# A change to a kernel

A Trainium2 kernel in raw Bass. Each change is traced through the code before it is run; then its result is given, and at the end why.

## The inputs

From the reference program:

~~~python
kernel_name = 'mk_decoder_preln_d2_seqx_r4_7da46f'
~~~

The reference program's inputs, by name, type and shape:

~~~text
x: float32 [2, 1024, 256]
ctx_1024: float32 [2, 154, 256]
mask_BxSxS2_bk1: bool [2, 1024, 154]
L0_attn_Wq: float32 [256, 512]
L0_attn_Wk: float32 [256, 1024]
L0_attn_Wv: float32 [256, 512]
L0_attn_Wb: float32 [256, 8]
L0_attn_Wa: float32 [256, 4]
L0_attn_Wg: float32 [256, 256]
L0_attn_Wo: float32 [256, 256]
L0_attn_A_log: float32 [4]
L0_attn_dt_bias: float32 [4]
L0_attn_wq_conv: float32 [512, 4]
L0_attn_wk_conv: float32 [1024, 4]
L0_attn_wv_conv: float32 [512, 4]
L0_attn_o_norm_weight: float32 [64]
L0_xattn_Wq: float32 [1024, 256]
L0_xattn_bq: float32 [1024]
L0_xattn_Wkv: float32 [2048, 256]
L0_xattn_bkv: float32 [2048]
L0_xattn_Wo: float32 [256, 1024]
L0_xattn_bo: float32 [256]
L0_ffn_Wg: float32 [256, 8]
L0_ffn_W1: float32 [8, 256, 1024]
L0_ffn_b1: float32 [8, 1024]
L0_ffn_W2: float32 [8, 1024, 256]
L0_ffn_b2: float32 [8, 256]
L1_attn_Wqkv: float32 [768, 256]
L1_attn_Wproj: float32 [256, 256]
L1_attn_bproj: float32 [256]
L1_xattn_Wq: float32 [256, 256]
L1_xattn_bq: float32 [256]
L1_xattn_Wk: float32 [256, 256]
L1_xattn_bk: float32 [256]
L1_xattn_Wv: float32 [256, 256]
L1_xattn_bv: float32 [256]
L1_xattn_Wo: float32 [256, 256]
L1_xattn_bo: float32 [256]
L1_ffn_gate_w: float32 [32, 256]
L1_ffn_gate_bias: float32 [32]
L1_ffn_expert_gate: float32 [32, 128, 256]
L1_ffn_expert_up: float32 [32, 128, 256]
L1_ffn_expert_down: float32 [32, 256, 128]
L1_ffn_shared_gate: float32 [256, 256]
L1_ffn_shared_up: float32 [256, 256]
L1_ffn_shared_down: float32 [256, 256]
~~~

## The kernel

This version passes the check below. Parts that the changes do not touch are left out, as marked.

~~~python
from contextlib import ExitStack
import numpy as np
import concourse.bass as bass
from concourse import mybir
F32 = mybir.dt.float32
F32R = mybir.dt.float32r
BF16 = mybir.dt.bfloat16
I32 = mybir.dt.int32
U8 = mybir.dt.uint8
ALU = mybir.AluOpType
ACT = mybir.ActivationFunctionType
AX = mybir.AxisListType.X
P = 128
B, T, D = 2, 1024, 256
NT = B * T // P
TB = T // P
KD = D // P
S2 = 154
HALF = S2 // 2
EPS = 1e-5
NEG = -1e30
H, DK, DV, NH, KSZ = 4, 128, 64, 2, 4
R = P // B
CT = R // NH
NC = T // CT
NB = 8
BT_ = T // NB
CB = BT_ // CT
NCH = (H * DK + NH * H * DK + NH * H * DV) // P
LEVELS = [1, 2, 4, 8, 16, 32]
XH, XD = 16, 64
NE0, FF, CAP = 8, 1024, 512
DIGIT = 3
AH, AD, WIN = 16, 16, 128
NE1, TOPK, NG, TOPG, FI, RSCALE = 32, 8, 4, 2, 128, 2.5
NSH = 2
# ... lines 37 to 80 left out
    def __init__(self, sem):
        self.sem, self.n, self.at = sem, 0, {}
    def mark(self, *step):
        self.n += 1
        self.at[step] = self.n
class Bank:
    def __init__(self, ap, filled, emptied):
        self.ap, self.filled, self.emptied, self.n, self.at = ap, filled, emptied, 0, {}
    def turn(self, *step):
        self.n += 1
        self.at[step] = self.n
class Engine:
    def __init__(self, e, own):
        self.e, self.own, self.n, self.known = e, own, 0, {}
    def wait_ge(self, sem, value):
        if value > self.known.get(id(sem), 0):
            self.e.wait_ge(sem, value)
            self.known[id(sem)] = value
    def step(self, instruction):
        self.n += 1
        instruction.then_inc(self.own, 1)
    def settle(self):
        self.wait_ge(self.own, self.n)
def bc(ap, n):
    return ap.unsqueeze(len(ap.shape)).broadcast_to(list(ap.shape) + [n])
def program(nc, a, out, stages="ABCDEF"):
    _, at, _, _ = constant_arrays()
    with ExitStack() as ctx:
        def sem(name):
            return ctx.enter_context(nc.semaphore(name))
        def sb(name, shape, dt=F32, ctx=ctx):
            return ctx.enter_context(nc.sbuf_tensor(name, shape, dt))
        banks = [Bank(ctx.enter_context(nc.psum_tensor(f"bank{i}", [P, 512], F32))[:, :],
                      sem(f"bank{i}_filled"), sem(f"bank{i}_emptied")) for i in range(8)]
        own = {k: sem(f"{k}_steps") for k in ("pe", "dve", "act", "pool", "sp")}
        X = sb("X", [P, NT, D])
# ... lines 117 to 126 left out
        XT = sb("XT", [P, KD, B * T], ctx=before_f)
# ... lines 128 to 137 left out
        def load_constants(y):
            for i in range(4):
                tiles = slice(i * NT // 4, (i + 1) * NT // 4)
                y.e.dma_start(X[:, tiles, :], a["x"].rearrange("b (t p) d -> p (b t) d", p=P)[:, tiles, :]).then_inc(x_in[i], 16)
            y.e.dma_start(wide[:, :], a["wide"]).then_inc(const_in, 16)
            y.e.dma_start(small[:, :], a["small"]).then_inc(const_in, 16)
            y.e.dma_start(masks[:].rearrange("p a b c -> p (a b c)"), a["masks"]).then_inc(const_in, 16)
        def weight_view(name, w, lo, part=P):
            k, n = a[name].shape[0] // part, a[name].shape[1]
            return w[0:part, lo:lo + k * n].rearrange("p (k n) -> p k n", k=k), lo + k * n
        def by_rows(name, part=P):
            return a[name].rearrange("(k p) n -> p k n", p=part)
        def on_all(name):
            n = a[name].shape[0]
            return a[name].rearrange("(o n) -> o n", o=1).broadcast_to([P, n])
        def fence(e, k):
            if k == stages[0]:
                e.wait_ge(const_in, 48)
                for q in x_in:
                    e.wait_ge(q, 16)
            elif k == "D" and "C" in stages:
                e.wait_ge(x_back, 16 * (NT // 2))
            else:
                for done, value in x_done[stages[stages.index(k) - 1]]:
                    e.wait_ge(done, value)
        def newton(v, var, r, t):
            v.step(v.e.tensor_tensor(t, r, r, ALU.mult)); v.settle()
            v.step(v.e.tensor_tensor(t, t, var, ALU.mult)); v.settle()
            v.step(v.e.tensor_scalar(t, t, -0.5, 1.5, ALU.mult, ALU.add)); v.settle()
            return v.e.tensor_tensor(r, r, t, ALU.mult)
        def plan_norm(k):
            for c in (ln_var, ln_exp, ln_rstd):
                c.mark(k)
# ... lines 171 to 183 left out
        def norm_statistics_act(s, k):
            s.wait_ge(ln_var.sem, ln_var.at[k,])
            s.step(s.e.activation(rs[:, 2, :], rs[:, 0, :], ACT.Ln)); s.settle()
            s.e.activation(rs[:, 1, :], rs[:, 2, :], ACT.Exp, scale=-0.5).then_inc(ln_exp.sem, 1)
        def normalize_dve(v, k, n2, bank, turns=range(NT // 2)):
            i = turns.index(n2)
            if i > 1:
                v.wait_ge(bank(turns[i - 2]).filled, bank(turns[i - 2]).at[k, "ln", turns[i - 2]])
            for m in range(2):
                n = 2 * n2 + m
                last = v.e.tensor_scalar(xn[:, i % 2, m, :], X[:, n, :], mv[:, n, 0:1], rs[:, 1, n:n + 1],
                                         ALU.subtract, ALU.mult)
            last.then_inc(xn_ready.sem, 1)
        def normalize_pe(t, k, n2, b, turns=range(NT // 2)):
            t.wait_ge(const_in, 48)
            t.wait_ge(xn_ready.sem, xn_ready.at[k, n2])
            t.wait_ge(b.emptied, b.at[k, "ln", n2] - 1)
            for m in range(2):
                for c in range(KD):
                    i = t.e.transpose(b.ap[:, (c * 2 + m) * P:(c * 2 + m + 1) * P],
                                      xn[:, turns.index(n2) % 2, m, c * P:(c + 1) * P], ident)
            i.then_inc(b.filled, 1)
        def normalize_act(s, k, n2, b):
            s.wait_ge(b.filled, b.at[k, "ln", n2])
            s.e.activation(XT[:, :, n2 * 2 * P:(n2 + 1) * 2 * P], b.ap.rearrange("p (k c) -> p k c", k=KD),
                           ACT.Copy).then_inc(b.emptied, 1)
        def stage_a(sx):
# ... lines 211 to 216 left out
            def place(home, *shape):
                w, first = spare[home]
                n = int(np.prod(shape))
                spare[home][1] += n
                assert first + n <= 8192, (home, first + n)
                letters = "abcdef"[:len(shape)]
                return w[:, first:first + n].rearrange(f"p ({' '.join(letters)}) -> p {' '.join(letters)}",
                                                       **dict(zip(letters, shape)))
# ... lines 225 to 233 left out
            KQ = [place("wb", CB, H, B * (R + CT)), t_("KQ1", [P, CB, H, B * (R + CT)])]
# ... lines 235 to 238 left out
            E = [t_(f"E{i}", [P, CB, H, R]) for i in range(2)]
# ... lines 240 to 256 left out
            osq = t_("osq", [P, H, DV])
            ssq, ors, ort = (t_(n, [P, 2, H]) for n in ("ssq", "ors", "ort"))
            gt = t_("gt", [P, 2, H, DV])
            OT = t_("OT", [P, KD, B, 2 * R])
            CP = NC // 2
# ... lines 262 to 267 left out
            decays = nc.dram_tensor("decays", [NC * H, B, R], F32).ap()
            grown = nc.dram_tensor("grown", [NC * H, B * (R + CT)], F32).ap()
            LV = len(LEVELS)
# ... lines 271 to 273 left out
            def acc_of(n, c):
                i = tiles.index(c)
                return acc[:, turns.index((n, i)) % 3] if (n, i) in turns else first_acc[:, i % 11]
            def before_in_acc(n, c):
                i = tiles.index(c)
                if (n, i) in turns:
                    k = turns.index((n, i)) - 3
                    return (turns[k][0], tiles[turns[k][1]]) if k >= 0 else None
                return (n, tiles[i - 11]) if i >= 11 else None
# ... lines 283 to 303 left out
            def conv_of(t):
                n, q = (t + 7) // 4, (t + 7) % 4
                return [(n, i) for i in tiles[4 * q:4 * q + 4]] if 1 <= n < NB else []
# ... lines 307 to 310 left out
            for t in range(-2, NC + 3):
                C, A_, B_ = t, t + 1, t + 2
# ... lines 313 to 648 left out
            def vector(v):
# ... lines 650 to 653 left out
                for s in order:
# ... lines 655 to 657 left out
                    elif what == "conv":
                        _, n, c = s
                        A_ = acc_of(n, c)
# ... lines 661 to 698 left out
                    elif what == "small":
                        n = s[1]
                        cs = slice(n * CB, (n + 1) * CB)
                        C = cn[:, n % 2]
# ... lines 703 to 723 left out
                        v.wait_ge(coef_ready.sem, coef_ready.at[c // CB,])
                        if c > 2:
                            emptied(v, "ks", c - 3)
                        v.e.tensor_tensor(vp[c % 3], heads(b.ap), bc(svs[c // CB % 2][:, c % CB, :], DV), ALU.mult).then_inc(b.emptied, 1)
                    elif what == "kq":
                        c = s[1]
                        n, cc = c // CB, c % CB
                        v.wait_ge(e_ready.sem, e_ready.at[n,])
                        filled(v, *s)
                        v.e.tensor_tensor(nt[c % 2], heads(b.ap), E[n % 2][:, cc], ALU.mult)
                        v.e.tensor_tensor(btm[c % 3][:], heads(b.ap[:, H * R:], CT),
                                          E[n % 2][:, cc].rearrange("p h (t i) -> p h i t", i=NH)[:, :, 1, :],
                                          ALU.mult).then_inc(b.emptied, 1)
                        emptied(v, *s)
                    elif what == "xi":
                        c = s[1]
                        mask = lambda w: masks[:, 0, w, :].unsqueeze(1).broadcast_to([P, H, R])
                        v.wait_ge(x_start.sem, x_start.at[c,])
                        v.e.copy_predicated(xx[c % 2][:, 1], mask(1), nt[c % 2])
                        filled(v, *s)
                        v.e.copy_predicated(xx[c % 2][:, 0], mask(0), heads(b.ap)).then_inc(b.emptied, 1)
                    elif what == "X":
                        _, c, l = s
                        filled(v, *s)
                        if l < LV - 1:
                            i = v.e.copy_predicated(xx[c % 2], masks[:, l].unsqueeze(2).broadcast_to([P, 2, H, R]),
                                                    b.ap.rearrange("p (w h r) -> p w h r", w=2, h=H))
                        else:
                            i = v.e.copy_predicated(xx[c % 2][:, 1], masks[:, l, 1, :].unsqueeze(1).broadcast_to([P, H, R]),
                                                    heads(b.ap[:, H * R:]))
                        i.then_inc(b.emptied, 1)
                    elif what == "ks":
                        c = s[1]
                        emptied(v, "vt", c)
                        filled(v, *s)
                        v.e.tensor_tensor(wr[:], heads(b.ap), vp[c % 3], ALU.subtract).then_inc(b.emptied, 1)
                    elif what == "u":
                        c = s[1]
                        filled(v, *s)
                        v.e.tensor_tensor(ud[:], heads(b.ap), bc(kdc[c // CB % 3][:, c % CB, :], DV), ALU.mult).then_inc(ud_ready.sem, 1)
                    elif what == "su":
                        c = s[1]
                        v.wait_ge(sd_ready.sem, sd_ready.at[c,])
                        for bb in range(B):
                            v.wait_ge(banks[5 + bb].filled, turn(5 + bb, "su", c))
                            v.e.tensor_tensor(S[:, bb], Sd[:, bb], heads(banks[5 + bb].ap), ALU.add).then_inc(banks[5 + bb].emptied, 1)
                    elif what == "var":
                        n = s[1]
                        for pr in range(2):
                            v.wait_ge(banks[7].emptied, turn(7, "o", 2 * n + pr))
                            oc = Oc[:, (2 * n + pr) % 4]
                            v.settle()
                            v.step(v.e.tensor_tensor(osq[:], oc, oc, ALU.mult)); v.settle()
                            v.step(v.e.reduce_sum(ssq[:, pr, :], osq[:], AX))
                        v.settle()
                        emptied(v, "qn", n)
                        v.e.scalar_tensor_tensor(ssq[:], ssq[:], 1.0 / DV, qe[n % 3][:], ALU.mult, ALU.add).then_inc(o_var.sem, 1)
                        v.wait_ge(o_exp.sem, o_exp.at[n,])
                        newton(v, ssq[:], ors[:], ort[:]).then_inc(o_root.sem, 1)
                        v.wait_ge(o_root.sem, o_root.at[n,])
                    elif what == "weigh":
                        p = s[1]
                        v.wait_ge(gated.sem, gated.at[p,])
                        v.step(v.e.tensor_tensor(gt[:, p % 2], gt[:, p % 2], Oc[:, p % 4], ALU.mult)); v.settle()
                        v.e.tensor_tensor(gt[:, p % 2], gt[:, p % 2], bc(ors[:, p % 2, :], DV), ALU.mult).then_inc(weighed.sem, 1)
                    elif what == "out":
                        n = s[1]
                        xs = X[:].rearrange("p (b n) d -> p b n d", b=B)[:, :, n, :]
                        filled(v, *s)
                        v.e.tensor_tensor(xs, xs, b.ap.rearrange("p (b d) -> p b d", b=B), ALU.add).then_inc(b.emptied, 1)
            def scalar(c):
                norm_statistics_act(c, "A")
                fence(c, "A")
                for s in order:
                    what, b = s[0], at.get(s)
                    if what == "ln":
                        normalize_act(c, "A", s[1], b)
                    elif what == "conv":
                        _, n, j = s
                        c.wait_ge(w_in, 128)
                        c.wait_ge(history.sem, history.at[n, j] if n else 1)
                        if before_in_acc(n, j):
                            c.wait_ge(silu_done.sem, silu_done.at[before_in_acc(n, j)])
                        filled(c, *s)
                        new = b.ap[:, 0:B * BT_].rearrange("p (b t) -> p b t", b=B)
                        c.e.activation(praw[:, j, :, KSZ - 1:], new, ACT.Copy)
                        c.e.activation(acc_of(n, j), new, ACT.Copy, scale=convw[:, j, KSZ - 1:KSZ]).then_inc(b.emptied, 1)
                    elif what == "silu":
                        _, n, j = s
                        acc_ = acc_of(n, j).rearrange("p b (c t) -> p c b t", c=CB)
                        if j < H:
                            dst = KQ[n % 2][:, :, j, B * R:].rearrange("p c (b t) -> p c b t", b=B)
                        elif j < H + NH * H:
                            dst = KQ[n % 2][:, :, (j - H) % H, 0:B * R].rearrange("p c (b t i) -> p c b t i", b=B, i=NH)[:, :, :, :, (j - H) // H]
                        else:
                            q = j - H - NH * H
                            dst = Vv[n % 2][:, q % 2].rearrange("p c b (t i) -> p c b t i", i=NH)[:, :, :, :, q // 2]
                        if n > 1 and j >= 3 * H:
                            filled(c, "vt", CB * (n - 1) - 1)
                        elif n > 1:
                            filled(c, "kq", CB * (n - 1) - 1)
                            c.wait_ge(grown_ready.sem, grown_ready.at[n - 2, CB - 1])
                            c.wait_ge(q_squared.sem, q_squared.at[n - 2,])
                        c.wait_ge(conv_done.sem, conv_done.at[n, j])
                        for bb in range(B):
                            i = c.e.activation(dst[:, :, bb, :], acc_[:, :, bb, :], ACT.Silu)
                        i.then_inc(silu_done.sem, 1)
                    elif what == "gates" and s[1] == 0:
                        beta = z[:, :, 0:2 * H]
                        c.wait_ge(gate_dve.sem, gate_dve.at[0,])
                        c.step(c.e.activation(za, za, ACT.Exp, scale=-1.0))
                        c.step(c.e.activation(beta, beta, ACT.Exp, scale=-1.0))
                        c.step(c.e.activation(alog[:, :], alog[:, :], ACT.Exp)); c.settle()
                        c.e.activation(za, za, ACT.Ln, bias=1.0).then_inc(gate_act.sem, 1)
                    elif what == "gates" and s[1] == 2:
                        b6 = banks[6]
                        c.wait_ge(gate_dve.sem, gate_dve.at[2,])
                        for bb in range(B):
                            i = c.e.activation(GCe[:, :, bb, :].rearrange("p (c e) h -> p e c h", e=2),
                                               b6.ap[:, bb * P:(bb + 1) * P].rearrange("p (e c h) -> p e c h", e=2, h=H), ACT.Exp)
                        i.then_inc(b6.emptied, 1)
                        c.wait_ge(b6.emptied, turn(6, "gates", 1))
                        c.e.activation(eKd[:], eKd[:], ACT.Exp).then_inc(gate_act.sem, 1)
                    elif what == "rows":
                        filled(c, *s)
                        gr = b.ap[:, 0:P].rearrange("p (b r) -> p b r", b=B)
                        c.e.activation(eGT[:, 0:B * R], b.ap[:, 0:P], ACT.Exp)
                        c.e.activation(eGT[:, B * R:].rearrange("p (b t) -> p b t", b=B),
                                       gr.rearrange("p b (t i) -> p b i t", i=NH)[:, :, 0, :], ACT.Exp)
                        c.e.activation(GT[:, :, :], gr, ACT.Copy).then_inc(b.emptied, 1)
                    elif what == "kt":
                        _, n, cc = s
                        if n > 1:
                            filled(c, "su", CB * (n - 2) + cc)
                        filled(c, *s)
                        c.e.activation(kn[n % 2][:, cc], heads(b.ap, DK), ACT.Copy).then_inc(b.emptied, 1)
                    elif what == "sq":
                        _, n, cc = s
                        emptied(c, "kt", n, cc)
                        if n:
                            c.wait_ge(coef_ready.sem, coef_ready.at[n - 1,])
                        for h in range(H):
                            i = c.e.activation(junk[:, h, :], kn[n % 2][:, cc, h, :], ACT.Square, accum_out=kss[:, cc, h:h + 1])
                        i.then_inc(squared.sem, 1)
                    elif what == "small":
                        n = s[1]
                        c.wait_ge(root_in.sem, root_in.at[n,])
                        c.step(c.e.activation(rt[:], kss[:], ACT.Ln)); c.settle()
                        c.e.activation(rk[:], rt[:], ACT.Exp, scale=-0.5).then_inc(root_exp.sem, 1)
                    elif what == "edge":
                        n = s[1]
                        c.wait_ge(shifted.sem, shifted.at[n,])
                        c.e.activation(E[n % 2][:], E[n % 2][:], ACT.Exp).then_inc(decayed.sem, 1)
                    elif what == "Y":
                        _, ch, l = s
                        filled(c, *s)
                        c.e.activation(y_[ch % 2], heads(b.ap), ACT.Copy).then_inc(b.emptied, 1)
                    elif what == "u":
                        ch = s[1]
                        c.wait_ge(ud_ready.sem, ud_ready.at[ch,])
                        c.e.activation(ut[ch % 2][:], heads(b.ap), ACT.Copy).then_inc(b.emptied, 1)
                    elif what == "o2" and s[1] % 2:
                        p = s[1] // 2
                        if p > 3:
                            c.wait_ge(weighed.sem, weighed.at[p - 4,])
                        c.wait_ge(banks[7].filled, turn(7, "o", p))
                        c.e.activation(Oc[:, p % 4], heads(banks[7].ap), ACT.Copy).then_inc(banks[7].emptied, 1)
                    elif what == "var":
                        n = s[1]
                        c.wait_ge(o_var.sem, o_var.at[n,])
                        c.step(c.e.activation(ort[:], ssq[:], ACT.Ln)); c.settle()
                        c.e.activation(ors[:], ort[:], ACT.Exp, scale=-0.5).then_inc(o_exp.sem, 1)
                    elif what == "gate":
                        p = s[1]
                        if p > 1:
                            filled(c, "ot", p - 2)
                        filled(c, *s)
                        c.e.activation(flat(gt[:, p % 2]), b.ap[:, 0:D], ACT.Silu).then_inc(b.emptied, 1)
                    elif what == "ot":
                        p = s[1]
                        if p > 1:
                            filled(c, "out", p // 2 - 1)
                        filled(c, *s)
                        c.e.activation(OT[:, :, :, p % 2 * R:(p % 2 + 1) * R], b.ap[:, 0:2 * P].rearrange("p (k b t) -> p k b t", k=KD, b=B),
                                       ACT.Copy).then_inc(b.emptied, 1)
            def gpsimd(g_):
                g_.e.memset(S[:, :, :, :], 0.0)
                g_.e.memset(praw[:, :, :, 0:KSZ - 1], 0.0).then_inc(history.sem, 1)
                g_.wait_ge(w_in, 128)
                rows = lambda x: x.rearrange("p c h r -> p (c h) r")
                for s in order:
                    what = s[0]
                    if what == "conv" and s[1]:
                        _, n, c = s
                        g_.wait_ge(conv_done.sem, conv_done.at[n - 1, c])
                        g_.e.tensor_copy(praw[:, c, :, 0:KSZ - 1], praw[:, c, :, BT_:BT_ + KSZ - 1]).then_inc(history.sem, 1)
                    elif what == "edge":
                        n = s[1]
                        e_ = rows(E[n % 2][:])
                        cs = slice(n * CB, (n + 1) * CB)
                        g_.wait_ge(decays_in[n % 2], 32 * (n // 2 + 1))
                        g_.step(g_.e.tensor_tensor(e_, e_, bc(G[:, cs, :].rearrange("p c h -> p (c h)"), R), ALU.subtract)); g_.settle()
                        g_.e.tensor_tensor(e_, e_, const("after").unsqueeze(1).broadcast_to([P, CB * H, R]),
                                           ALU.add).then_inc(shifted.sem, 1)
                    elif what == "decay":
                        n = s[1]
                        e_ = rows(E[n % 2][:])
                        g_.wait_ge(decayed.sem, decayed.at[n,])
                        g_.wait_ge(coef_ready.sem, coef_ready.at[n,])
                        g_.e.tensor_tensor(e_, e_, bc(cn[:, n % 2].rearrange("p c h -> p (c h)"), R), ALU.mult).then_inc(e_ready.sem, 1)
                    elif what == "grow":
                        _, n, cc = s
                        view = lambda x: x[:, cc].rearrange("p h r -> p (h r)")
                        g_.wait_ge(grown_in[n % 2], 16 * (n // 2 + 1))
                        g_.wait_ge(silu_done.sem, silu_done.at[n, H - 1])
                        g_.e.tensor_tensor(view(KQg[n % 2]), view(KQg[n % 2]), view(KQ[n % 2]),
                                           ALU.mult).then_inc(grown_ready.sem, 1)
                    elif what == "qs":
                        n = s[1]
                        g_.wait_ge(silu_done.sem, silu_done.at[n, H - 1])
                        if n:
                            filled(g_, "qn", n - 1)
                        for cc in range(CB):
                            q = KQ[n % 2][:, cc, :, B * R:].rearrange("p h (b t) -> p h b t", b=B)
                            i = g_.e.tensor_tensor(qsq[:, cc // 2, :, :, cc % 2 * CT:(cc % 2 + 1) * CT], q, q, ALU.mult)
                        i.then_inc(q_squared.sem, 1)
                    elif what == "xi":
                        c = s[1]
                        if c > 1:
                            filled(g_, "u", c - 2)
                        g_.e.tensor_copy(xx[c % 2].rearrange("p w h r -> p (w h) r"),
                                         block.unsqueeze(1).broadcast_to([P, 2 * H, R])).then_inc(x_start.sem, 1)
                    elif what == "ks":
                        c = s[1]
                        g_.wait_ge(gate_act.sem, gate_act.at[2,])
                        if c:
                            g_.wait_ge(banks[5].emptied, turn(5, "su", c - 1))
                            emptied(g_, "su", c - 1)
                        else:
                            g_.wait_ge(history.sem, 1)
                        g_.e.tensor_tensor(Sd[:].rearrange("p b h d -> p (b h) d"), S[:].rearrange("p b h d -> p (b h) d"),
                                           bc(GCe[:, c].rearrange("p b h -> p (b h)"), DV), ALU.mult).then_inc(sd_ready.sem, 1)
                    elif what == "gate":
                        p = s[1]
                        emptied(g_, *s)
                        g_.e.tensor_tensor(gt[:, p % 2], gt[:, p % 2], onw[:, :].unsqueeze(1).broadcast_to([P, H, DV]),
                                           ALU.mult).then_inc(gated.sem, 1)
            return tensor, vector, scalar, gpsimd, sync
        def stage_b(sx):
            t_ = lambda name, shape, dt=F32: sb("b_" + name, shape, dt, ctx=sx)
            MT, QB, NPB, LAG = XH * XD // P, 2 * P, 6, 3
            U = NT * XH // 2
            ctxT = t_("ctx", [P, KD, B * S2])
            bq, bk = t_("bq", [P, MT]), t_("bk", [P, MT])
            bv, bo = t_("bv", [P, XH * XD]), t_("bo", [P, D])
            wk, lo = weight_view("b_wk", wb, 0)
            wv, lo = weight_view("b_wv", wb, lo)
            wq, lo = weight_view("b_wq", wb, lo)
            wo, lo = weight_view("b_wo", wb, lo)
            KT = t_("KT", [P, MT, B * S2])
            V = t_("V", [HALF, B, 2, XH, XD + 1])
            Q = [t_(f"Q{i}", [P, MT, QB]) for i in range(2)]
            Pm = [t_(f"P{i}", [P, 2, S2]) for i in range(NPB)]
            PT = [t_(f"PT{i}", [HALF, 2, 2, P]) for i in range(NPB)]
            mx, rec = t_("mx", [P, NPB, 2]), t_("rec", [P, 4, 4])
            AO = [t_(f"AO{i}", [P, XH, XD]) for i in range(2)]
            AOT = [t_(f"AOT{i}", [P, MT, P]) for i in range(2)]
            k_in, v_in, q_in = sem("b_keys_in"), sem("b_values_in"), weights_in["B"]
            v_ones, bq_scaled = sem("b_v_ones"), sem("b_bq_scaled")
            max_ready = Count(sem("b_max_ready"))
            unit = lambda u: (u // 8, u % 8 // 2, u % 2)
            order = [("key", m) for m in range(MT)]
            for n2 in range(NT // 2):
                order += [("ln", n2), ("value", n2 // 4, n2 // 2 % 2, n2 % 2)]
            order += [("query", 0, m) for m in range(MT)]
            for u in range(U + 2 * LAG + 6):
                n2, j = u // 16, u % 16
                if u < U:
                    order += [("score", u)]
                    if j % 2 and n2 + 1 < NT // 2:
                        order += [("query", n2 + 1, j // 2)]
                if 0 <= u - LAG < U:
                    order += [("turn", u - LAG)]
                if 0 <= u - 2 * LAG < U:
                    order += [("mix", u - 2 * LAG)]
                w = u - 2 * LAG - 8
                if w >= 0 and w % 8 < 2 and w // 8 < NT:
                    order += [("across", w // 8, w % 8)]
                if w >= 0 and w % 8 == 3 and w // 8 < NT:
                    order += [("out", w // 8)]
            w = U - 8
            order += [s for s in [("across", NT - 1, 0), ("across", NT - 1, 1), ("out", NT - 1)] if s not in order]
            misc = 0
            at = {}
            plan_norm("B")
            for s in order:
                k = ("B",) + s
                what = s[0]
                if what == "key":
                    i = s[1] % 6
                elif what == "score":
                    i = s[1] % 2
                    max_ready.mark(s[1])
                elif what == "turn":
                    i = 2 + s[1] % 2
                elif what == "mix":
                    i = 4 + s[1] // 2 % 2
                else:
                    i = 6 + misc % 2
                    misc += 1
                if what == "ln":
                    xn_ready.mark("B", s[1])
                if what != "mix" or s[1] % 2:
                    banks[i].turn(*k)
                at[s] = banks[i]
            x_done["B"] = [(banks[i].emptied, banks[i].n) for i in (6, 7)]
            filled = lambda e, *s: e.wait_ge(at[s].filled, at[s].at[("B",) + s])
            emptied = lambda e, *s: e.wait_ge(at[s].emptied, at[s].at[("B",) + s])
            free = lambda e, *s: e.wait_ge(at[s].emptied, at[s].at[("B",) + s] - 1)
            ln_bank = lambda n2: at["ln", n2]
            rows = lambda par: slice(par * XD, (par + 1) * XD)
            def sync(y):
                fence(y, "B")
                y.e.dma_start(wk, by_rows("b_wk")).then_inc(k_in, 16)
                y.e.dma_start(ctxT[:, :, :], a["ctxT"].rearrange("(k p) n -> p k n", p=P)).then_inc(k_in, 16)
                y.e.dma_start(bk[:, :], a["b_bk"]).then_inc(k_in, 16)
                y.e.dma_start(wv, by_rows("b_wv")).then_inc(v_in, 16)
                y.e.dma_start(bv[:, :], on_all("b_bv")).then_inc(v_in, 16)
                y.e.dma_start(wq, by_rows("b_wq")).then_inc(q_in, 16)
                y.e.dma_start(bq[:, :], a["b_bq"]).then_inc(q_in, 16)
                y.e.dma_start(wo, by_rows("b_wo")).then_inc(q_in, 16)
                y.e.dma_start(bo[:, :], on_all("b_bo")).then_inc(q_in, 16)
            def tensor(t):
                fence(t, "B")
                for s in order:
                    what, b = s[0], at[s]
                    if what == "key":
                        m = s[1]
                        t.wait_ge(k_in, 48)
                        free(t, *s)
                        for j in range(KD):
                            i = t.e.matmul(b.ap[:, 0:B * S2], wk[:, j, m * P:(m + 1) * P], ctxT[:, j, :], start=j == 0,
                                           stop=j == KD - 1, skip_group_check=True)
                        i.then_inc(b.filled, 1)
                    elif what == "ln":
                        normalize_pe(t, "B", s[1], b)
                    elif what == "value":
                        _, bb, hf, n = s
                        first = bb * S2 + hf * HALF
                        t.wait_ge(v_in, 32)
                        free(t, *s)
                        for j in range(KD):
                            i = t.e.matmul(b.ap[0:HALF, :], ctxT[:, j, first:first + HALF], wv[:, j, n * 512:(n + 1) * 512],
                                           start=j == 0, stop=j == KD - 1, skip_group_check=True)
                        i.then_inc(b.filled, 1)
                    elif what == "query":
                        _, n2, m = s
                        t.wait_ge(q_in, 64)
                        emptied(t, "ln", n2)
                        free(t, *s)
                        for j in range(KD):
                            i = t.e.matmul(b.ap[:, 0:QB], wq[:, j, m * P:(m + 1) * P], XT[:, j, n2 * QB:(n2 + 1) * QB],
                                           start=j == 0, stop=j == KD - 1, skip_group_check=True)
                        i.then_inc(b.filled, 1)
                    elif what == "score":
                        n, g4, par = unit(s[1])
                        bb, r = n // TB, rows(par)
                        emptied(t, "query", n // 2, MT - 2)
                        emptied(t, "query", n // 2, MT - 1)
                        for m in range(MT - 6, MT):
                            emptied(t, "key", m)
                        free(t, *s)
                        for j in range(2):
                            m = g4 * 2 + j
                            i = t.e.matmul(b.ap[:, j * S2:(j + 1) * S2], Q[n // 2 % 2][r, m, n % 2 * P:(n % 2 + 1) * P],
                                           KT[r, m, bb * S2:(bb + 1) * S2], start=True, stop=True, tile_position=(par * XD, 0),
                                           skip_group_check=True)
                        i.then_inc(b.filled, 1)
                    elif what == "turn":
                        u = s[1]
                        emptied(t, "score", u)
                        free(t, *s)
                        for j in range(2):
                            for hf in range(2):
                                lo = (2 * j + hf) * P
                                i = t.e.transpose(b.ap[0:HALF, lo:lo + P], Pm[u % NPB][:, j, hf * HALF:(hf + 1) * HALF], ident)
                        i.then_inc(b.filled, 1)
                    elif what == "mix":
                        u = s[1]
                        n, g4, par = unit(u)
                        emptied(t, "turn", u)
                        for q in (2, 3):
                            emptied(t, "value", 1, q // 2, q % 2)
                        t.wait_ge(v_ones, 1)
                        if par == 0:
                            t.wait_ge(b.emptied, b.at["B", "mix", u + 1] - 1)
                        for j in range(2):
                            lo = (2 * j + par) * (XD + 1)
                            for hf in range(2):
                                i = t.e.matmul(b.ap[:, lo:lo + XD + 1], PT[u % NPB][:, j, hf, :],
                                               V[:, n // TB, hf, g4 * 4 + 2 * j + par, :], start=hf == 0, stop=hf == 1,
# ... lines 1125 to 1227 left out
            def gpsimd(g):
                fence(g, "B")
                g.e.memset(V[:, :, :, :, XD:XD + 1], 1.0).then_inc(v_ones, 1)
            return tensor, vector, scalar, gpsimd, sync
        def stage_c(sx):
# ... lines 1233 to 1235 left out
            ND = 30 // DIGIT
            normed = nc.dram_tensor("normed", [B * T, D], F32).ap()
            summed = nc.dram_tensor("summed", [B * T, D], F32).ap()
# ... lines 1239 to 1308 left out
            def fetch(y, e_):
                y.e.dma_start(w1[e_ % 2], a["c_w1"][e_].rearrange("(k p) n -> p k n", p=P)).then_inc(wt_in[e_ % 2], 16)
                y.e.dma_start(w2[e_ % 2], a["c_w2"][e_].rearrange("(k p) n -> p k n", p=P)).then_inc(wt_in[e_ % 2], 16)
# ... lines 1312 to 1391 left out
            def rank(v, b):
                part = lambda lo: b.ap[:, lo:lo + P].rearrange("p (e n) -> p e n", e=NE0)
                v.step(v.e.tensor_copy(w3[:], part(2 * P))); v.settle()
                v.step(v.e.tensor_tensor_scan(fe(rk_), ones[:, 0:P], fe(w3), 0.0, ALU.mult, ALU.add)); v.settle()
                v.step(v.e.tensor_tensor(rk_[:], rk_[:], w3[:], ALU.subtract)); v.settle()
                v.step(v.e.tensor_copy(cand[:, :], rk_[:, :, 0])); v.settle()
                v.e.tensor_tensor(rk_[:], rk_[:], part(P), ALU.add).then_inc(b.emptied, 1)
# ... lines 1399 to 1536 left out
        def stage_d(sx):
            t_ = lambda name, shape, dt=F32: sb("d_" + name, shape, dt, ctx=sx)
            NQ4, NPB = AH // 4, 8
            G = 2 * NT
# ... lines 1541 to 1546 left out
            QT, KT = t_("QT", [P, NQ4, 3, P]), t_("KT", [P, NQ4, 3, P])
            V = t_("V", [P, 3, AH, 32])
            OT = [t_(f"OT{i}", [P, 2, P]) for i in range(2)]
            raw, rot = t_("raw", [P, 2 * D]), t_("rot", [P, 2 * D])
            Pm = [t_(f"P{i}", [P, 2, 2 * P]) for i in range(NPB)]
            PT = [t_(f"PT{i}", [P, 2, 2 * P]) for i in range(NPB)]
            mx, rec = t_("mx", [P, NPB, 2]), t_("rec", [P, 8])
            AO = [t_(f"AO{i}", [P, AH, AD]) for i in range(2)]
            AOT = [t_(f"AOT{i}", [P, KD, P]) for i in range(2)]
# ... lines 1556 to 1595 left out
            def sync(y):
                fence(y, "D")
                y.e.dma_start(wqkv, by_rows("d_wqkv")).then_inc(w_in, 16)
                y.e.dma_start(wo, by_rows("d_wo")).then_inc(w_in, 16)
                y.e.dma_start(bo[:, :], on_all("d_bo")).then_inc(w_in, 16)
# ... lines 1601 to 1799 left out
            def gpsimd(g):
                fence(g, "D")
                for i in range(2):
                    g.e.memset(qk[i][:, :, :, :], 0.0)
                g.e.memset(V[:, :, :, AD + 1:], 0.0)
                g.e.memset(V[:, :, :, AD:AD + 1], 1.0).then_inc(cleared, 1)
            return tensor, vector, scalar, gpsimd, sync
        def stage_e(sx):
            t_ = lambda name, shape, dt=F32: sb("e_" + name, shape, dt, ctx=sx)
            MT, NPB = AH * 32 // P, 8
            G = 2 * NT
# ... lines 1811 to 1818 left out
            KT = t_("KT", [P, MT, B * S2])
            V = t_("V", [HALF, B, 2, AH, 32])
            OT = [t_(f"OT{i}", [P, 2, P]) for i in range(2)]
            Q = [t_(f"Q{i}", [P, MT, 4 * P]) for i in range(2)]
            Pm = [t_(f"P{i}", [P, 2, S2]) for i in range(NPB)]
            PT = [t_(f"PT{i}", [HALF, 2, 2, P]) for i in range(NPB)]
            mx, rec = t_("mx", [P, NPB, 2]), t_("rec", [P, 8])
            AO = [t_(f"AO{i}", [P, AH, AD]) for i in range(2)]
            AOT = [t_(f"AOT{i}", [P, KD, P]) for i in range(2)]
# ... lines 1828 to 1869 left out
            def sync(y):
                fence(y, "E")
                for view, name in ((wq, "e_wq"), (wk, "e_wk"), (wv, "e_wv"), (wo, "e_wo")):
                    y.e.dma_start(view, by_rows(name)).then_inc(w_in, 16)
                y.e.dma_start(ctxT[:, :, :], a["ctxT"].rearrange("(k p) n -> p k n", p=P)).then_inc(w_in, 16)
                y.e.dma_start(bq[:, :], a["e_bq"]).then_inc(w_in, 16)
                y.e.dma_start(bk[:, :], a["e_bk"]).then_inc(w_in, 16)
                y.e.dma_start(mask8[:, :, :], a["mask"].rearrange("(n p) s -> p n s", p=P)).then_inc(w_in, 16)
                y.e.dma_start(bv[:, :], on_all("e_bv")).then_inc(w_in, 16)
                y.e.dma_start(bo[:, :], on_all("e_bo")).then_inc(w_in, 16)
# ... lines 1880 to 2050 left out
            def gpsimd(g):
                fence(g, "E")
                g.e.memset(V[:, :, :, :, AD + 1:], 0.0)
                g.e.memset(V[:, :, :, :, AD:AD + 1], 1.0).then_inc(cleared, 1)
                g.wait_ge(w_in, 160)
                g.step(g.e.tensor_scalar(keep[:, :, :], mask8[:, :, :], -2e38, 1e38, ALU.mult, ALU.add)); g.settle()
                g.e.tensor_scalar(keep[:, :, :], keep[:, :, :], -1e9, None, ALU.max).then_inc(keep_ready, 1)
            return tensor, vector, scalar, gpsimd, sync
        def stage_f(sx):
            t_ = lambda name, shape, dt=F32: sb("f_" + name, shape, dt, ctx=sx)
            NEX, NR, NQ = NE1 + NSH, 5, NT // 4
# ... lines 2062 to 2064 left out
            XH, XL = (t_(name, [P, KD, B * T], F32R) for name in ("XH", "XL"))
# ... lines 2066 to 2071 left out
            NH_ = 3
# ... lines 2073 to 2080 left out
            NP, LAG, ROUTE = 4 * NEX, 2, 8
# ... lines 2082 to 2122 left out
            def fetch(y, j):
                e_ = expert[j]
                y.e.dma_start(wr[j % NR][:, 0:2 * D].rearrange("p (k n) -> p k n", k=4),
                              a["f_gu"][e_].rearrange("(k p) n -> p k n", p=P)).then_inc(wr_in[j % NR], 16)
                y.e.dma_start(wr[j % NR][:, 2 * D:3 * D], a["f_d"][e_]).then_inc(wr_in[j % NR], 16)
            def sync(y):
                fence(y, "F")
                y.e.dma_start(gw[:, :, :], by_rows("f_gate")).then_inc(g_in, 16)
                y.e.dma_start(gb[:, :], on_all("f_gb")).then_inc(g_in, 16)
                for j in range(NEX):
                    if j >= NR:
                        y.wait_ge(split_done.sem, split_done.at[j - NR,])
                    fetch(y, j)
            def three(t, out_, lhsT, rhs, k, nk):
                for n, (x, y) in enumerate(((1, 0), (0, 1), (0, 0))):
                    i = t.e.matmul(out_, lhsT[x], rhs[y], start=n == 0 and k == 0, stop=n == 2 and k == nk - 1,
                                   skip_group_check=True)
                return i
# ... lines 2141 to 2300 left out
            def gpsimd(g):
                fence(g, "F")
                for j in range(NEX):
                    g.wait_ge(high_done.sem, high_done.at[j,])
                    g.e.tensor_tensor(Wp[j % 2][:, 1], wr[j % NR], whole(Wp[j % 2][:, 0]), ALU.subtract).then_inc(split_done.sem, 1)
# ... lines 2306 to 2316 left out
        def _(e):
            t = Engine(e, own["pe"])
            for part in parts:
                part[0](t)
        @block.vector
        def _(e):
            v = Engine(e, own["dve"])
            for part in parts:
                part[1](v)
        @block.scalar
        def _(e):
            c = Engine(e, own["act"])
            for part in parts:
                part[2](c)
        @block.gpsimd
        def _(e):
            g = Engine(e, own["pool"])
            for part in parts:
                part[3](g)
        @block.sync
        def _(e):
            y = Engine(e, own["sp"])
            load_constants(y)
            for part in parts:
                part[4](y)
            for done, value in x_done[stages[-1]]:
                y.wait_ge(done, value)
            for n in range(NT):
                e.dma_start(out.rearrange("b (t p) d -> p (b t) d", p=P)[:, n, :], X[:, n, :]).then_inc(out_written, 16)
            e.wait_ge(out_written, 16 * NT)
# ... lines 2347 to 2365 left out
    def spread(w):
        wide_ = np.zeros((AH, 32) + w.shape[1:], w.dtype)
        wide_[:, 0:AD] = w.reshape((AH, AD) + w.shape[1:])
        return wide_.reshape((AH * 32,) + w.shape[1:])
# ... lines 2370 to 2386 left out
def kernel(**inputs):
    import concourse.bacc as _bacc
    from concourse.bass_utils import run_bass_kernel_spmd as _run
    arrays = lay_out({k: np.asarray(v) for k, v in inputs.items()})
    nc = _bacc.Bacc("TRN2", target_bir_lowering=False, num_devices=1)
    args = {n: nc.dram_tensor("in_" + n, v.shape, mybir.dt.from_np(v.dtype), kind="ExternalInput").ap()
            for n, v in arrays.items()}
    out = nc.dram_tensor("out_0", (B, T, D), F32, kind="ExternalOutput").ap()
    program(nc, args, out)
    r = _run(nc, [{"in_" + n: v for n, v in arrays.items()}], core_ids=[0])
    return r.results[0]["out_0"]
~~~

## The check

Each version is built for the chip and then run in the instruction-level simulator with its race detector on. The run must end, and the outputs must be finite and agree with the reference within bounds. A version can fail by a data race, a semaphore race, a deadlock, NaN or inf, wrong values, a read of memory that it has not written, or a refusal by the build. The simulator fills memory that was never written with NaN and refuses most reads of bytes that still belong to an earlier tile.

## Change 1, to the kernel above

~~~diff
--- before.py
+++ after.py
@@ -921,6 +921,8 @@
                         n = s[1]
                         e_ = rows(E[n % 2][:])
                         cs = slice(n * CB, (n + 1) * CB)
+                        g_.step(g_.e.tensor_scalar(ort[:], ort[:], 1e-6, -0.5, ALU.add, ALU.pow)); g_.settle()
+                        g_.step(g_.e.tensor_tensor(ort[:], ort[:], ort[:], ALU.pow)); g_.settle()
                         g_.wait_ge(decays_in[n % 2], 32 * (n // 2 + 1))
                         g_.step(g_.e.tensor_tensor(e_, e_, bc(G[:, cs, :].rearrange("p c h -> p (c h)"), R), ALU.subtract)); g_.settle()
                         g_.e.tensor_tensor(e_, e_, const("after").unsqueeze(1).broadcast_to([P, CB * H, R]),
~~~

### Trace

1. The diff has one hunk, in `stage_a`'s `gpsimd`, branch `what == "edge"`. It adds two Pool instructions ahead of the `decays_in` wait: `tensor_scalar(ort[:], ort[:], 1e-6, -0.5, ALU.add, ALU.pow)` and `tensor_tensor(ort[:], ort[:], ort[:], ALU.pow)`, each stepped on Pool's own semaphore and settled. The buffer touched is `ort`, SBUF, `[P, 2, H]` F32. No bank, slot count or other semaphore changes.

2. Who else touches `ort`? The declaration is `ssq, ors, ort = (t_(n, [P, 2, H]) for n in ("ssq", "ors", "ort"))`. Among the printed lines there are two users. Scalar "var": `c.wait_ge(o_var.sem, o_var.at[n,])`, then `activation(ort[:], ssq[:], ACT.Ln)`, settle, then `activation(ors[:], ort[:], ACT.Exp, scale=-0.5)` with `o_exp`. Vector "var": after `v.wait_ge(o_exp.sem, ...)`, `newton(v, ssq[:], ors[:], ort[:])` writes `ort` as `t` three times and reads it last, signalling `o_root`. Both are scratch uses: each "var" writes `ort` with Ln before any read.

3. First trip, n = 0. Before the first "edge", what has written `ort`? Pool's program begins with `memset(S...)`, `memset(praw...)`, then `g_.wait_ge(w_in, 128)`. Neither memset covers `ort`. The "var" step for block 0 needs `Oc`, copied from bank 7 after output matmuls for chunks of block 0. Those depend on the "kq" step, which waits `e_ready.at[n,]`; `e_ready` is raised by Pool's "decay" of block n, which waits `decayed`, which Scalar raises after `shifted`, which Pool's "edge" of block n raises. So edge 0 precedes kq 0. The output of a chunk uses the masked query–key product `btm`, written in "kq", so "o" of chunk 0 and hence "var" 0 come after edge 0. The matmul lines are in the left-out `tensor`, but `btm[c % 3]` has no other visible purpose.

4. Therefore on edge 0 the added `tensor_scalar` reads `ort` with no earlier writer in stage A. Could a left-out line write `ort` earlier? The name is created in `stage_a` through `t_`, with the stage's own context; stage A is the first stage, so no earlier stage has left data in those bytes. The left-out vector parts cover "gates", "conv" and "small", among others; whether one of them uses `ort` as scratch cannot be seen. The name pairs with `ors` and `ssq`, which are written in "var" alone on the printed lines. "small" has its own `rt`, `rk`, `kss`.

5. Is the unwritten read caught as such, or only as NaN? The check fills unwritten memory with NaN, and says that NaN on the way is a failure of its own kind, while a read of memory that was never written is another. `ort` in SBUF holds NaN on first read; `(NaN + 1e-6) ^ -0.5` is NaN, and `NaN ^ NaN` is NaN. Those values go back to `ort` only; Scalar's Ln overwrites all of it before any consumer reads, so the output stays clean of it. The finding at this point is an uninitialised read whose result is NaN on the way.

6. Now the ordering for later trips. At edge n, n = 1, Pool reads and writes `ort` with only its own `settle` and then `decays_in` after it. Earlier Pool waits: "conv" waits `conv_done`, "decay" `coef_ready`, "qs" waits `filled(g_, "qn", n - 1)`, "gate" waits its emptied bank, "ks" waits `su`. None is `o_root` or `o_exp`. Vector's "var" of block n−1 or n−2 runs newton on `ort` with signals `o_root`, which only Vector waits on visibly. Does some Pool wait imply it by program order? The "ks" waits on Vector's `emptied(g_, "su", c - 1)` order Pool after whatever precedes that "su" in Vector's order; a "var" earlier in `order` is then ordered before. The reverse direction remains: Pool's write at edge n against Scalar's next Ln. Scalar's "edge" waits `shifted.at[n,]`, after both additions, so Scalar's later "var" is ordered after. Whether every pair closes depends on the left-out construction of `order`. A race on a middle trip is possible, not certain.

7. Operand legality. `tensor_scalar` with immediates and `tensor_tensor` on Pool already occur in the file (`keep` and `e_`), all operands SBUF, as the Trainium skill's GPSIMD page requires. `ALU.pow` as a second operation on Pool is not ruled on; the Trainium skill does not say. The steps and settles count on Pool's own semaphore consistently, and no cycle arises since the added instructions wait on nothing else.

8. Weighing: the read of `ort` at edge 0, before any printed writer, is met on every schedule and comes ahead of any race with "var" at later blocks. The same instruction would carry NaN, but the fault is first a read of never-written bytes. The forecast is failure by an uninitialised read, with NaN on the way as the near alternative and a race as the third.

Verdict before the run: it reads memory that it has not written, or goes out of bounds (chance of passing: 4 in 100).

### Result

The version was refused by the build.

~~~text
AssertionError: tensor_scalar on nc.gpsimd: op0=add and op1=pow must each be one of bypass, add, subtract, mult, max, min, is_equal, is_gt, is_ge, is_le, is_lt, the Pool engine's TENSOR_SCALAR op set (neuron-cc: NCC_IXCG966 "Instruction engine check failed (Pool)"; a bit-vector op pair is a Vector-engine-only form there, NCC_IBIR766). not_equal and the bit-vector ops run on nc.vector.tensor_scalar; divide, pow, mod and abs_max on neither engine's tensor_scalar
  line 2397, in kernel: program(nc, args, out)
  line 2333, in program: @block.gpsimd
  line 2337, in _: part[3](g)
  line 924, in gpsimd: g_.step(g_.e.tensor_scalar(ort[:], ort[:], 1e-6, -0.5, ALU.add, ALU.pow)); g_.settle()
~~~

## Why change 1 failed

Another version passed the same check. Against the failing version:

~~~diff
--- before.py
+++ after.py
@@ -921,7 +921,7 @@
                         n = s[1]
                         e_ = rows(E[n % 2][:])
                         cs = slice(n * CB, (n + 1) * CB)
-                        g_.step(g_.e.tensor_scalar(ort[:], ort[:], 1e-6, -0.5, ALU.add, ALU.pow)); g_.settle()
+                        g_.step(g_.e.memset(ort[:], 2.0)); g_.settle()
                         g_.step(g_.e.tensor_tensor(ort[:], ort[:], ort[:], ALU.pow)); g_.settle()
                         g_.wait_ge(decays_in[n % 2], 32 * (n // 2 + 1))
                         g_.step(g_.e.tensor_tensor(e_, e_, bc(G[:, cs, :].rearrange("p c h -> p (c h)"), R), ALU.subtract)); g_.settle()
~~~

The message names the added line `g_.step(g_.e.tensor_scalar(ort[:], ort[:], 1e-6, -0.5, ALU.add, ALU.pow)); g_.settle()`. While `program` traces the Pool block, the builder checks both ALU operations. The second, `ALU.pow`, is outside the set it allows for `tensor_scalar` on `nc.gpsimd`: bypass, add, subtract, mult, max, min and the five comparisons it lists. The first, `ALU.add`, is allowed. The assertion is raised at the first "edge" in `order`, before any instruction runs. The rule comes from the message alone; it adds that pow is refused on Vector's `tensor_scalar` too, so moving the line to `nc.vector` would not help.

The repair puts `g_.e.memset(ort[:], 2.0)` in that place. This cures the refusal, because the illegal form is gone. The following `tensor_tensor(ort[:], ort[:], ort[:], ALU.pow)` stays and builds, so the limit belongs to the `tensor_scalar` form and not to pow on Pool in general. The memset also writes `ort` before that `tensor_tensor` reads it.

On a chip. The build refuses this version, so no program exists and nothing reaches a chip.

The trace in hindsight. Step 7 reached the deciding line and let it go. It noted that "`ALU.pow` as a second operation on Pool is not ruled on", then passed to semaphore counts, and step 8 ranked only faults met at run time. An open question of legality belongs before those, since the build comes before any read.

Its comfort was that `tensor_scalar` "already" occurs on Pool. The printed uses, on `keep`, take `ALU.mult, ALU.add` and `ALU.max` alone, so they support the instruction and its placement but give no precedent for pow. That comparison was available in the printed code.

The unwritten read argued in steps 3 to 5 is sound on the printed lines but was never reached; not run. The passing version does not have it, because its memset writes `ort` first. The race that step 6 left possible was not reported when the passing version, which still writes `ort` at every "edge", was run.

To carry over. When a change adds an ALU operation to a Pool `tensor_scalar`, check each of its two operations against the set that this instruction form allows on that engine, and settle this before any run-time fault; other uses of the same call with other operations are no precedent.
